# A change to a kernel

A Trainium2 kernel in raw Bass. Each change is traced through the code before it is run; then its result is given, and at the end why.

## The inputs

From the reference program:

~~~python
kernel_name = 'mk_flamingo_gated_d1_seqx_r4_c8a348'
~~~

The reference program's inputs, by name, type and shape:

~~~text
x: float32 [4, 512, 256]
ctx_1024: float32 [4, 512, 256]
g_xattn: float32 [1]
g_ffn: float32 [1]
L0_xattn_wq: float32 [1024, 256]
L0_xattn_wk: float32 [1024, 256]
L0_xattn_wv: float32 [1024, 256]
L0_xattn_wo: float32 [256, 1024]
L0_ffn_shared_up: float32 [2, 128, 256]
L0_ffn_shared_down: float32 [2, 256, 128]
L0_ffn_routed_up: float32 [16, 128, 256]
L0_ffn_routed_down: float32 [16, 256, 128]
L0_ffn_router_w: float32 [16, 256]
~~~

## The kernel

This version passes the check below. Parts that the changes do not touch are left out, as marked.

~~~python
from contextlib import ExitStack
import numpy as np
from concourse import mybir
F32 = mybir.dt.float32
F32R = mybir.dt.float32r
ALU = mybir.AluOpType
ACT = mybir.ActivationFunctionType
AX_X = mybir.AxisListType.X
P = 128
B, L, D = 4, 512, 256
H, DH, W = 16, 64, 64
QUAD = 32
ROPE_BASE = 10000.0
KC = D // P
TT = L // P
G = 4
GD = G * DH
GROUPS = H // G
UNITS = B * GROUPS
CHUNKS = UNITS * G
NS, NR, TOPK = 2, 16, 4
NE = NS + NR
SENT = 8 - TOPK
EPS = 1e-5
SCALE = float(DH) ** -0.5
MASKED = -1e30
PIECE = KC * D
WPIECES = 4 * GROUPS
RAW = 4
WARM_UP = 3
BUFS = 4
ORDER = [("k", 0), ("v", 0), ("q", 0), ("k", 1), ("q", 1), ("v", 1), ("q", 2), ("k", 2), ("v", 2), ("y", 0),
         ("q", 3), ("k", 3), ("v", 3), ("y", 1), ("y", 2), ("y", 3)]
PIECE_OF = {name: i for i, name in enumerate(ORDER)}
LO_ON_V = (0, 1, 2, 4, 6, 7, 8, 10, 12, 14, 16, 18, 20)
OPENED = 5
CLOSING = 61
WEIGHT_STEPS = {5: 9, 6: 10, 7: 11, 8: 12, 9: 13, 11: 14, 13: 15, 41: 16, 45: 17, 49: 18, 51: 19, 53: 20, 55: 21}
PRELOADED = 4
def products(stationary, moving):
    (sh, sl), (mh, ml) = stationary, moving
    return ((sh, mh), (sh, ml), (sl, mh))
def build(nc, x_d, ctx_d, gx_d, gf_d, w_d, e_d, rw_d, cos_d, sin_d, mask_d, ident_d, out_d):
    with ExitStack() as ctx:
        def sb(name, shape, dt=F32):
            return ctx.enter_context(nc.sbuf_tensor(name, shape, dt))
        def sem(name):
            return ctx.enter_context(nc.semaphore(name))
# ... lines 49 to 52 left out
        xTh = [sb(f"xTh{i}", [P, KC, L], F32R) for i in range(2)]
        xTl = [sb(f"xTl{i}", [P, KC, L], F32R) for i in range(2)]
        craw = sb("craw", [P, KC, L])
        cos = sb("cos", [P, L])
        sin = sb("sin", [P, L])
# ... lines 58 to 82 left out
        gate_bc = arena[:, 0:NR * L].rearrange("p (e n) -> p e n", e=NR)
# ... lines 84 to 86 left out
        pT = sb("pT", [P, 4, TT, P])
# ... lines 88 to 92 left out
        act_g = sneg_a[:, :, :, :].rearrange("p a t c -> p a (t c)")
        act_f = prob[:, :, :, :].rearrange("p a t c -> p a (t c)")
# ... lines 95 to 104 left out
        gT = craw[0:QUAD, 0, :]
        logits = craw[:, 1, 0:TT * QUAD].rearrange("p (t e) -> p t e", t=TT)
        gate = craw[:, 1, TT * QUAD:2 * TT * QUAD].rearrange("p (t e) -> p t e", t=TT)
        gT_d = nc.dram_tensor("gate_scratch", (B, NR, L), F32).ap()
        ring = [ctx.enter_context(nc.psum_tensor(f"ring{i}", [P, 2, L], F32)) for i in range(2)]
        psS = [ctx.enter_context(nc.psum_tensor(f"psS{i}", [P, TT, P], F32)) for i in range(2)]
        psT = ctx.enter_context(nc.psum_tensor("psT", [P, TT, P], F32))
        psO = ctx.enter_context(nc.psum_tensor("psO", [P, L], F32))
        in_x = [sem(f"in_x{b}") for b in range(B)]
        in_x0 = [sem(f"in_x0_{half}") for half in range(2)]
        in_ctx = sem("in_ctx")
        in_ctx0 = [sem(f"in_ctx0_{kc}") for kc in range(KC)]
        in_raw = [sem(f"in_raw{i}") for i in range(RAW)]
        in_ident, in_rope = sem("in_ident"), sem("in_rope")
        in_const = sem("in_const")
        idle_set = sem("idle_set")
        pool_init = sem("pool_init")
# ... lines 122 to 125 left out
        c_hi, c_lo = sem("c_hi"), sem("c_lo")
# ... lines 127 to 129 left out
        ln_norm = sem("ln_norm")
        xT_pe, xT_hi, xT_lo = sem("xT_pe"), sem("xT_hi"), sem("xT_lo")
# ... lines 132 to 139 left out
        p_pe, p_out = sem("p_pe"), sem("p_out")
        oT_pe, oT_hi, oT_lo = sem("oT_pe"), sem("oT_hi"), sem("oT_lo")
        y_pe, y_out = sem("y_pe"), sem("y_out")
        dve_link, pool_link = sem("dve_link"), sem("pool_link")
        r_pe, r_sub, r_exp = sem("r_pe"), sem("r_sub"), sem("r_exp")
        gT_out, gT_dram = sem("gT_out"), sem("gT_dram")
        xn_turned, x1_turned = sem("xn_turned"), sem("x1_turned")
        gate_in = [sem(f"gate_in{i}") for i in range(NR)]
        up_pe, f_gelu, f_mul = sem("up_pe"), sem("f_gelu"), sem("f_mul")
        f_hi, f_lo, down_pe = sem("f_hi"), sem("f_lo"), sem("down_pe")
        z_out, out_done = sem("z_out"), sem("out_done")
        def slot(i):
            return i if i < NE else i - NE
        def expert_piece(e):
            return WPIECES + e
# ... lines 155 to 185 left out
        experts = [(b, e) for b in range(B) for e in range(NE)]
        N = len(experts)
        after = {n: [] for n in range(N + 2)}
        for e in range(NS + PRELOADED, NE):
            after[e - PRELOADED].append(("w", expert_piece(e)))
        for b in range(B - 1):
            for e, kind in ((3, "stat"), (4, "norm_a"), (4, "norm_b")):
                after[b * NE + e].append((kind, B + b + 1))
            for quarter in range(4):
                after[b * NE + 5 + quarter].append(("turn", 4 * (b + 1) + quarter))
            for e, kind in ((9, "xhi"), (10, "xlo"), (11, "r"), (12, "rexp"), (13, "pick_a"), (14, "pick_b"),
                            (15, "gT")):
                after[b * NE + e].append((kind, b + 1))
            after[b * NE + 15] += [("spread", 4 * (b + 1) + quarter) for quarter in range(4)]
        for b in range(B):
            for quarter, e in enumerate((9, 12, 16, 17)):
                after[b * NE + e].append(("back", 4 * b + quarter))
            after[b * NE + NE + 1].append(("z", b))
        in_ring = ("xT", "q", "k", "v", "y", "r")
# ... lines 205 to 210 left out
        def banks(job):
            if job in ring_at:
                r = ring[ring_at[job] % 2]
                return [r[:, 0, :], r[:, 1, :]]
            return [psT[:, :, :].rearrange("p t c -> p (t c)"),
                    psO[:, :]]
        def both_banks(job):
            return ring[ring_at[job] % 2]
        def rotated(kind, u, pair=1):
            if kind == "k":
                return 2 * u + pair + 1
            return pair + 1 if u == 0 else u + 2
        def joined(kind, u, pair=1):
            return 2 * u + pair + 1 if kind == "k" or u < 2 else u + 3
        def rotations(kind, u):
            if kind == "k" or u == 0:
                return [(rotated(kind, u, pair), slice(pair, pair + 1)) for pair in range(2)]
            return [(rotated(kind, u), slice(0, 2))]
        def released(job):
            kind, n = job
            return {"xT": (xT_lo, n + 1), "q": (qk_mul[0], rotated("q", n)), "k": (qk_mul[1], rotated("k", n)),
                    "v": (v_out, n + 1), "y": (y_out, n + 1),
                    "r": (r_sub, n + 1)}[kind]
        def fillings(u):
            return u // 2 + 1
        def side(j):
            return 0 if j < B else (j - B) % 2
        def wait_w_lo(eng, i):
            on_v = sum(n <= i for n in LO_ON_V)
            if i in LO_ON_V:
                eng.wait_ge(w_lo_v, on_v)
            else:
                eng.wait_ge(w_lo_p, i + 1 - on_v)
        def wait_slot_free(eng, i):
            if i >= NE:
                kind, g = ORDER[slot(i)]
                eng.wait_ge(y_pe if kind == "y" else v_pe, (B - 1) * GROUPS + g + 1)
        def gated_parts(n):
            if n < NS:
                return xTh[1][:, n, :], xTl[1][:, n, :]
            return oTh[:, n % 2, :], oTl[:, n % 2, :]
        def sums(b, kc):
            if b % 2:
                return ring[1][:, kc, :]
            return psS[kc][:, :, :].rearrange("p t c -> p (t c)")
        def z_of(b):
            return x[:, b, :, :].rearrange("p t d -> p (t d)").rearrange("p (k n) -> p k n", k=KC)
# ... lines 258 to 260 left out
        def _(sp):
            def load_piece(i):
                if i >= RAW:
                    sp.wait_ge(w_hi, i - RAW + 1)
                    wait_w_lo(sp, i - RAW)
                src = w_d[i] if i < WPIECES else e_d[i - WPIECES]
                sp.dma_start(raw[:, i % RAW, :], src).then_inc(in_raw[i % RAW], 16)
            def load_ctx(b):
                sp.wait_ge(c_lo, b + 1)
                sp.dma_start(craw[:, :, :], ctx_d[b]).then_inc(in_ctx, 16)
            def shift_values(u):
                sp.wait_ge(v_out, u + 1)
                sp.dma_start(v_sh[W:P, u % 2, :, :], v_al[0:W, u % 2, :, :]).then_inc(v_in[u % 2], 16)
                sp.dma_start(v_sh[0:W, u % 2, 1:TT, :],
                             v_al[W:P, u % 2, 0:TT - 1, :]).then_inc(v_in[u % 2], 16)
            def spread_gates(n):
                b, quarter = divmod(n, 4)
                if quarter == 0:
                    sp.wait_ge(gT_out, b + 1)
                    sp.dma_start(gT_d[b], gT[0:NR, :]).then_inc(gT_dram, 16)
                    sp.wait_ge(gT_dram, 16 * (b + 1))
                for r in range(quarter * NR // 4, (quarter + 1) * NR // 4):
                    if b:
                        sp.wait_ge(f_mul, (b - 1) * NR + r + 1)
                    elif r == 0:
                        sp.wait_ge(qk_rot[0], joined("q", UNITS - 1))
                        sp.wait_ge(qk_rot[1], joined("k", UNITS - 1))
                    elif r == 4:
                        sp.wait_ge(s_pe, CHUNKS)
                        sp.wait_ge(s_exp, CHUNKS)
                    sp.dma_start(gate_bc[:, r, :],
                                 gT_d[b, r].partition_broadcast(P)).then_inc(gate_in[r], 16)
            load_piece(0)
            for kc in range(KC):
                sp.dma_start(craw[:, kc, :], ctx_d[0][:, kc, :]).then_inc(in_ctx0[kc], 16)
            for half in range(2):
                part = slice(2 * half, 2 * half + 2)
                sp.dma_start(x[:, 0, part, :], x_d[0][:, part, :]).then_inc(in_x0[half], 16)
            load_piece(1)
            sp.dma_start(ident[:, :], ident_d).then_inc(in_ident, 16)
            load_piece(2)
            sp.dma_start(cos[:, :], cos_d).then_inc(in_rope, 16)
            sp.dma_start(sin[:, :], sin_d).then_inc(in_rope, 16)
            load_piece(3)
            for dst, src in ((mask[:, :, :], mask_d), (rw[:, :, :], rw_d),
                             (gates_in[:, 0:1], gx_d.partition_broadcast(P)),
                             (gates_in[:, 1:2], gf_d.partition_broadcast(P))):
                sp.dma_start(dst, src).then_inc(in_const, 16)
            def store(b):
                for i in range(4):
                    part = slice(i % 2 * (L // 2), (i % 2 + 1) * (L // 2))
                    sp.wait_ge(z_out, 4 * b + i + 1)
                    sp.dma_start(out_d[b][:, i // 2, part], z_of(b)[:, i // 2, part]).then_inc(out_done, 16)
            def do(job):
                kind, n = job
                if kind == "w" and n + RAW < WPIECES + NE:
                    load_piece(n + RAW)
                elif kind == "q" and n % GROUPS == 0 and n // GROUPS + 1 < B:
                    b = n // GROUPS + 1
                    sp.dma_start(x[:, b, :, :], x_d[b]).then_inc(in_x[b], 16)
                    load_ctx(b)
                elif kind == "v":
                    shift_values(n)
                elif kind == "spread":
                    spread_gates(n)
                elif kind == "z":
                    store(n)
# ... lines 328 to 340 left out
        def _(pool):
            links = [0]
            def link(ins):
                links[0] += 1
                ins.then_inc(pool_link, 1)
                pool.wait_ge(pool_link, links[0])
# ... lines 347 to 352 left out
            def rotate_q(n):
                part = swap[:, 0, :, :]
                pool.wait_ge(qk_swap[0], rotated("q", n))
                link(pool.tensor_tensor(part, part, sin[:, :].unsqueeze(1).to_broadcast(part.shape),
                                        ALU.mult))
                pool.wait_ge(qk_mul[0], rotated("q", n))
                pool.tensor_tensor(qT[:, n % 2, :, :], qT[:, n % 2, :, :], part,
                                   ALU.add).then_inc(qk_rot[0], 1)
            def rotate_pair(i, n, pair):
                part = swap[:, i, pair, :]
                dst = (qT, kT)[i][:, n % 2, pair, W * i:W * i + L]
                pool.wait_ge(qk_swap[i], rotated("qk"[i], n, pair))
                link(pool.tensor_tensor(part, part, sin[:, :], ALU.mult))
                pool.wait_ge(qk_mul[i], rotated("qk"[i], n, pair))
                pool.tensor_tensor(dst, dst, part, ALU.add).then_inc(qk_rot[i], 1)
            def divide(c):
                pool.wait_ge(s_inv, c + 1)
                pool.tensor_tensor(prob[:, c % BUFS, :, :], prob[:, c % BUFS, :, :],
                                   rinv[:, c % BUFS, :].unsqueeze(2).to_broadcast([P, TT, P]),
                                   ALU.mult).then_inc(s_norm, 1)
            def do(job):
                kind, n = job
                if kind == "w" and n not in LO_ON_V:
                    pool.wait_ge(w_hi, n + 1)
                    pool.tensor_tensor(wl[:, slot(n), :], raw[:, n % RAW, :],
                                       wh[:, slot(n), :].bitcast(F32),
                                       ALU.subtract).then_inc(w_lo_p, 1)
                elif kind == "ctx":
                    pool.wait_ge(c_hi, n + 2)
                    pool.tensor_tensor(xTl[1][:, :, :], craw[:, :, :], xTh[1][:, :, :].bitcast(F32),
                                       ALU.subtract).then_inc(c_lo, 1)
                elif kind == "stat":
                    pool.wait_ge(ln_stat, n + 1)
                    if n:
                        pool.wait_ge(ln_norm, n)
                    power = pool.tensor_tensor(rstd[:, :], vare[:, :], mhalf[:, :], ALU.pow)
                    if n == 0:
                        power.then_inc(ln_rstd, 1)
                        return
                    link(power)
                    pool.tensor_tensor(shift[:, :], nmean[:, :], rstd[:, :], ALU.mult).then_inc(ln_rstd, 1)
            do(("stat", 0))
            pool.wait_ge(ln_norm, 1)
            do(("w", 3))
            pool.wait_ge(in_rope, 32)
            rotate_pair(1, 0, 0)
            rotate_pair(1, 0, 1)
            rotate_pair(0, 0, 0)
            rotate_pair(0, 0, 1)
# ... lines 402 to 427 left out
        def _(act):
            def round_bank_pair(dst, job, ready, done):
                act.wait_ge(ready, job[1] + 1)
                two = banks(job)
                if job in ring_at:
                    act.activation(dst[:, :, :], both_banks(job)[:, :, :], ACT.Copy).then_inc(done, 1)
                else:
                    act.activation(dst[:, 0, :], two[0], ACT.Copy)
                    act.activation(dst[:, 1, :], two[1], ACT.Copy).then_inc(done, 1)
            def gelu(n):
                act.wait_ge(up_pe, n + 1)
                if n >= 2:
                    act.wait_ge(f_lo, n - 1)
                act.activation(act_g[:, n % 2, :], ring[0][:, n % 2, :],
                               ACT.Gelu).then_inc(f_gelu, 1)
            def round_gated(n):
                b, e = experts[n]
                if e < NS:
                    act.wait_ge(f_gelu, n + 1)
                else:
                    act.wait_ge(f_mul, b * NR + e - NS + 1)
                if n < NS:
                    act.wait_ge(v_pe, UNITS)
                elif n < NS + 2:
                    act.wait_ge(y_pe, UNITS)
                else:
                    act.wait_ge(down_pe, KC * (n - 1))
                src = act_g if e < NS else act_f
                act.activation(gated_parts(n)[0], src[:, n % 2, :], ACT.Copy).then_inc(f_hi, 1)
            def expert(n):
                if 1 <= n <= N:
                    round_gated(n - 1)
                if n < N:
                    gelu(n)
            def do(job):
                kind, n = job
                if kind == "w":
                    act.wait_ge(in_raw[n % RAW], 16 * (n // RAW + 1))
                    wait_slot_free(act, n)
                    act.activation(wh[:, slot(n), :], raw[:, n % RAW, :], ACT.Copy).then_inc(w_hi, 1)
                elif kind == "ctx" and n == 0:
                    for kc in range(KC):
                        act.wait_ge(in_ctx0[kc], 16)
                        act.activation(xTh[1][:, kc, :], craw[:, kc, :], ACT.Copy).then_inc(c_hi, 1)
                elif kind == "ctx":
                    act.wait_ge(in_ctx, 16 * n)
                    act.wait_ge(v_pe, GROUPS * n)
                    act.activation(xTh[1][:, :, :], craw[:, :, :], ACT.Copy).then_inc(c_hi, 1)
                elif kind == "xT":
                    round_bank_pair(xTh[side(n)], job, xT_pe, xT_hi)
                elif kind == "v":
                    act.wait_ge(v_pe, n + 1)
                    if n >= 2:
                        act.wait_ge(oT_pe, 2 * (n - 1))
                        act.wait_ge(v_in[n % 2], 32 * (fillings(n) - 1))
                    act.activation(v_al[:, n % 2, :, :].rearrange("p t d -> p (t d)"),
                                   both_banks(job)[:, :, :].rearrange("p a n -> p (a n)"),
                                   ACT.Copy).then_inc(v_out, 1)
                elif kind == "expert":
                    expert(n)
                elif kind == "rexp":
                    act.wait_ge(r_sub, n + 1)
                    act.activation(lexp[:, :, :], lex[:, :, :], ACT.Exp).then_inc(r_exp, 1)
                elif kind == "xhi":
                    X = side(B + n)
                    act.wait_ge(xn_turned, 4 * n)
                    if n == 1:
                        act.wait_ge(down_pe, KC * NS)
                    else:
                        act.wait_ge(up_pe, NE * (n - 1))
                        act.wait_ge(r_pe, n - 1)
                    act.activation(xTh[X][:, :, :], xnT, ACT.Copy).then_inc(xT_hi, 1)
                elif kind in ("norm_a", "norm_b"):
                    normalise(n, kind)
            def normalise(j, kind):
                act.wait_ge(ln_rstd, j + 1)
                act.wait_ge(xT_pe, min(j, B + 1))
                if j > B + 1:
                    act.wait_ge(xn_turned, 4 * (j - B - 1))
                for t in range(TT // 2) if kind == "norm_a" else range(TT // 2, TT):
                    last = act.activation(xn[:, t, :], x[:, j % B, t, :], ACT.Identity,
                                          bias=shift[:, t:t + 1], scale=rstd[:, t:t + 1])
                if kind == "norm_b":
                    last.then_inc(ln_norm, 1)
            def softmax_numerator(c):
                act.wait_ge(s_max, c + 1)
                if c >= BUFS:
                    act.wait_ge(p_pe, c - BUFS + 1)
                for t in range(TT):
                    last = act.activation(prob[:, c % BUFS, t, :], sneg[c % BUFS][:, t, :], ACT.Exp,
                                          bias=nmax[:, c % 4, t:t + 1], scale=-1.0,
                                          accum_out=rsum[:, c % 4, t:t + 1])
                last.then_inc(s_exp, 1)
            def copy_transposed(c):
                act.wait_ge(p_pe, c + 1)
                if c >= 4:
                    act.wait_ge(oT_pe, c // 2 - 1)
                act.activation(pT[:, c % 4, :, :], psT[:, :, :], ACT.Copy).then_inc(p_out, 1)
            def round_att(p):
                act.wait_ge(oT_pe, p + 1)
                if p >= 2:
                    act.wait_ge(y_pe, p // 2)
                act.activation(oTh[:, p % 2, :], psO[:, :], ACT.Copy).then_inc(oT_hi, 1)
            for job in (("w", 0), ("ctx", 0), ("w", 1), ("w", 2), ("w", 3), ("xT", 0), ("w", 4), ("w", 5),
                        ("v", 0), ("w", 6)):
                do(job)
            act.wait_ge(in_const, consts)
            act.activation(tg[:, :], gates_in[:, :], ACT.Tanh).then_inc(tg_done, 1)
            act.activation(rw_parts[:, :, 0, :], rw[:, :, :], ACT.Copy).then_inc(rw_hi, 1)
            softmax_numerator(0)
            softmax_numerator(1)
# ... lines 539 to 584 left out
        def _(dve):
            links = [0]
            def link(ins):
                links[0] += 1
                ins.then_inc(dve_link, 1)
                dve.wait_ge(dve_link, links[0])
            def rest_bank_pair(dst, hi, job, hi_done, done):
                dve.wait_ge(hi_done, job[1] + 1)
                two = banks(job)
                if job in ring_at:
                    dve.tensor_tensor(dst[:, :, :], both_banks(job)[:, :, :], hi[:, :, :].bitcast(F32),
                                      ALU.subtract).then_inc(done, 1)
                else:
                    dve.tensor_tensor(dst[:, 0, :], two[0], hi[:, 0, :].bitcast(F32), ALU.subtract)
                    dve.tensor_tensor(dst[:, 1, :], two[1], hi[:, 1, :].bitcast(F32),
                                      ALU.subtract).then_inc(done, 1)
            def statistics(j):
                b = j % B
                if 1 <= j < B:
                    dve.wait_ge(in_x[b], 16)
                elif j:
                    dve.wait_ge(y_out, GROUPS * (b + 1))
                for t in range(TT):
                    if j == 0 and t % 2 == 0:
                        dve.wait_ge(in_x0[t // 2], 16)
                    last = dve.bn_stats(stats[:, t, :], x[:, b, t, :])
                link(last)
                for t in range(TT):
                    last = dve.bn_aggr(mv[:, t, :], stats[:, t, :])
                link(last)
                if j:
                    dve.tensor_scalar(nmean[:, :], mv[:, :, 0], -1.0, None, ALU.mult)
                dve.tensor_scalar(vare[:, :], mv[:, :, 1], EPS, None, ALU.add).then_inc(ln_stat, 1)
            def normalise_first():
                dve.wait_ge(ln_rstd, 1)
                for t in range(TT):
                    last = dve.tensor_scalar(xn[:, t, :], x[:, 0, t, :], mv[:, t, 0:1],
                                             rstd[:, t:t + 1], ALU.subtract, ALU.mult)
                last.then_inc(ln_norm, 1)
            def rotate(job, pair=None):
                kind, u = job
                i = "qk".index(kind)
                if u == 0:
                    dve.wait_ge(in_rope, 32)
                else:
                    dve.wait_ge(qk_rot[i], joined(kind, u - 1))
                if u >= 2:
                    dve.wait_ge(s_pe, G * (u - 1))
                dst = qT[:, u % 2, :, :] if kind == "q" else kT[:, u % 2, :, W:]
                for done, pairs in rotations(kind, u):
                    if pair is not None and pair != pairs.start:
                        continue
                    part = both_banks(job)[:, pairs, :]
                    dve.wait_ge(qk_pe[i], rotated("q", u, pairs.start) if u == 0 else u + 2)
                    dve.stream_shuffle(swap[:, i, pairs, :], part,
                                       [(lane + QUAD // 2) % QUAD for lane in range(QUAD)]
                                       ).then_inc(qk_swap[i], 1)
                    dve.tensor_tensor(dst[:, pairs, :], part,
                                      cos[:, :].unsqueeze(1).to_broadcast(part.shape),
                                      ALU.mult).then_inc(qk_mul[i], 1)
            def turn(dst, src, a):
                blocks = src[QUAD * a:QUAD * (a + 1), :, :].rearrange("p t (k c j) -> p t k c j", k=KC, c=4)
                for c in range(4):
                    to = dst[QUAD * c:QUAD * (c + 1), :, :].rearrange("p k (t a j) -> p t k a j", t=TT, a=4)
                    last = dve.transpose(to[:, :, :, a, :], blocks[:, :, :, c, :])
                return last
            def router(b):
                dve.wait_ge(r_pe, b + 1)
                if b == 0:
                    dve.wait_ge(c_lo, KC + B - 1)
                    dve.memset(gate[:, :, :], 0.0)
                by_tokens = banks(("r", b))[0][0:QUAD, :].rearrange("p (t a j) -> p t a j", t=TT, a=4)
                for a in range(4):
                    last = dve.transpose(logits[QUAD * a:QUAD * (a + 1), :, :], by_tokens[:, :, a, :])
                link(last)
                link(dve.tensor_tensor(lex[:, :, :], logits[:, :, 0:NR], logits[:, :, NR:], ALU.add))
                link(dve.tensor_reduce(lmax[:, :], lex[:, :, :], AX_X, ALU.max))
                dve.tensor_tensor(lex[:, :, :], lex[:, :, :],
                                  lmax[:, :].unsqueeze(2).to_broadcast([P, TT, NR]),
                                  ALU.subtract).then_inc(r_sub, 1)
            def pick_a(b):
                dve.wait_ge(r_exp, b + 1)
                link(dve.tensor_reduce(lsum[:, :], lexp[:, :, :], AX_X, ALU.add))
                link(dve.reciprocal(linv[:, :], lsum[:, :]))
                if b == 0:
                    dve.wait_ge(pool_init, 1)
                link(dve.tensor_tensor(pr[:, :, 0:NR], lexp[:, :, :],
                                       linv[:, :].unsqueeze(2).to_broadcast([P, TT, NR]), ALU.mult))
                for t in range(TT):
                    last = dve.max(top[:, t, :], pr[:, t, 0:NR])
                link(last)
            def pick_b(b):
                link(dve.memset(top[:, :, TOPK:8], -1.0))
                for t in range(TT):
                    last = dve.match_replace(rep[:, t, :], top[:, t, :], pr[:, t, :], -2.0)
                link(last)
                link(dve.scalar_tensor_tensor(gate[:, :, 0:NR], rep[:, :, 0:NR], -1.5, pr[:, :, 0:NR],
                                              ALU.is_lt, ALU.mult))
            def gated(n):
                b, e = experts[n]
                r = e - NS
                dve.wait_ge(f_gelu, n + 1)
                dve.wait_ge(gate_in[r], 16 * (b + 1))
                if b == 0 and r == 0:
                    dve.wait_ge(p_pe, CHUNKS)
                dve.wait_ge(f_hi, n - 1)
                dve.tensor_tensor(act_f[:, n % 2, :], act_g[:, n % 2, :], gate_bc[:, r, :],
                                  ALU.mult).then_inc(f_mul, 1)
            def rest_gated(n):
                b, e = experts[n]
                dve.wait_ge(f_hi, n + 1)
                hi, lo = gated_parts(n)
                src = act_g if e < NS else act_f
                dve.tensor_tensor(lo, src[:, n % 2, :], hi.bitcast(F32),
                                  ALU.subtract).then_inc(f_lo, 1)
            def expert(n):
                if 1 <= n <= N:
                    rest_gated(n - 1)
                if n < N and experts[n][1] >= NS:
                    gated(n)
            def do(job):
# ... lines 706 to 708 left out
                    dve.tensor_tensor(wl[:, slot(n), :], raw[:, n % RAW, :],
                                      wh[:, slot(n), :].bitcast(F32), ALU.subtract
                                      ).then_inc(w_lo_v, 1)
                elif kind == "ctx" and n == 0:
                    for kc in range(KC):
                        dve.wait_ge(c_hi, kc + 1)
                        dve.tensor_tensor(xTl[1][:, kc, :], craw[:, kc, :], xTh[1][:, kc, :].bitcast(F32),
                                          ALU.subtract).then_inc(c_lo, 1)
                elif kind == "stat":
                    statistics(n)
                elif (kind, n) == ("norm", 0):
                    normalise_first()
                elif kind == "xT":
                    rest_bank_pair(xTl[side(n)], xTh[side(n)], job, xT_hi, xT_lo)
                elif kind in "qk":
# ... lines 724 to 748 left out
                elif kind == "turn":
                    b, a = divmod(n, 4)
                    dve.wait_ge(ln_norm, B + b + 1)
                    if b == 1:
                        dve.wait_ge(oT_pe, CHUNKS // 2)
                    turn(xnT, xn, a).then_inc(xn_turned, 1)
                elif kind == "xlo":
                    X = side(B + n)
                    dve.wait_ge(xT_hi, B + n + 1)
                    dve.tensor_tensor(xTl[X][:, :, :], xnT, xTh[X][:, :, :].bitcast(F32),
                                      ALU.subtract).then_inc(xT_lo, 1)
                elif kind == "back":
                    b, a = divmod(n, 4)
                    dve.wait_ge(y_out, GROUPS * (b + 1))
                    if b == 0:
                        dve.wait_ge(oT_pe, CHUNKS // 2)
                    turn(x1T, x[:, b, :, :], a).then_inc(x1_turned, 1)
                elif kind == "expert":
                    expert(n)
                elif kind == "z":
                    dve.wait_ge(x1_turned, 4 * (n + 1))
                    for i in range(4):
                        kc, part = i // 2, slice(i % 2 * (L // 2), (i % 2 + 1) * (L // 2))
                        dve.wait_ge(down_pe, KC * (NE * (n + 1) - 1) + kc + 1)
                        dve.scalar_tensor_tensor(z_of(n)[:, kc, part], sums(n, kc)[:, part],
                                                 tg[:, 1:2], x1T[:, kc, part],
                                                 ALU.mult, ALU.add).then_inc(z_out, 1)
            def score_max(c):
                dve.wait_ge(s_pe, c + 1)
                if c == 0:
                    dve.wait_ge(in_const, consts)
                if c >= BUFS:
                    dve.wait_ge(s_exp, c - BUFS + 1)
                for t in range(TT):
                    last = dve.tensor_tensor_reduce(sneg[c % BUFS][:, t, :], psS[c % 2][:, t, :],
                                                    mask[:, min(t, 1), :], -SCALE, -MASKED * 1e3,
                                                    ALU.add, ALU.min, nmax[:, c % 4, t:t + 1])
                last.then_inc(s_max, 1)
            def invert(c):
                dve.wait_ge(s_exp, c + 1)
                if c >= BUFS:
                    dve.wait_ge(s_norm, c - BUFS + 1)
                dve.reciprocal(rinv[:, c % BUFS, :], rsum[:, c % BUFS, :]).then_inc(s_inv, 1)
            def rest_att(p):
                dve.wait_ge(oT_hi, p + 1)
                dve.tensor_tensor(oTl[:, p % 2, :], psO[:, :], oTh[:, p % 2, :].bitcast(F32),
                                  ALU.subtract).then_inc(oT_lo, 1)
            for job in (("w", 0), ("ctx", 0), ("stat", 0), ("w", 1), ("w", 2), ("norm", 0)):
                do(job)
            rotate(("k", 0), 0)
            do(("xT", 0))
            rotate(("k", 0), 1)
            do(("w", 4))
            rotate(("q", 0))
            rotate(("k", 1), 0)
# ... lines 804 to 820 left out
            for c, jobs in steps:
                if c == G + 3:
                    dve.wait_ge(rw_hi, 1)
                    dve.tensor_tensor(rw_parts[:, :, 1, :], rw[:, :, :],
                                      rw_parts[:, :, 0, :].bitcast(F32), ALU.subtract).then_inc(rw_lo, 1)
                if c % 2 == 0:
                    score_max(c)
                    score_max(c + 1)
                invert(c - 1)
                if c in attended:
                    rest_att(attended[c])
                for job in jobs:
                    do(job)
            invert(60)
            router(0)
            score_max(62)
            invert(61)
            rest_att(29)
            score_max(63)
            pick_a(0)
# ... lines 841 to 861 left out
        def _(pe):
            def product(out, stationary, moving, start=True, stop=True, check=False):
                n = len(stationary)
                for i, (s, m) in enumerate(zip(stationary, moving)):
                    for j, (a, b) in enumerate(products(s, m)):
                        last = pe.matmul(out, a, b, start=start and i == 0 and j == 0,
                                         stop=stop and i == n - 1 and j == 2,
                                         skip_group_check=check)
                return last
            def weights(i):
                pe.wait_ge(w_hi, i + 1)
                wait_w_lo(pe, i)
            def cols(i, a, n):
                return wh[:, slot(i), a:a + n], wl[:, slot(i), a:a + n]
            def keep_warm(count):
                bank = psS[0][:, :, :].rearrange("p t c -> p (t c)")
                for _ in range(count):
                    pe.matmul(bank, idle[:, 0:P], idle[:, :],
                              start=True, stop=True)
            def claim(job):
                if job == last_y:
                    pe.wait_ge(*released(ring_jobs[-1]))
                elif job in ring_at:
                    at = ring_jobs.index(job)
                    if at >= 2:
                        pe.wait_ge(*released(ring_jobs[at - 2]))
                elif job[0] == "r":
                    pe.wait_ge(p_out, CHUNKS)
                    pe.wait_ge(r_sub, job[1])
            def up(n):
                b, e = experts[n]
                i = expert_piece(e)
                if b == 0:
                    weights(i)
                if n < 2:
                    pe.wait_ge(*released(("r", 0)))
                else:
                    pe.wait_ge(f_gelu, n - 1)
                if e == 0:
                    pe.wait_ge(xT_lo, B + b + 1)
                X = side(B + b)
                product(ring[0][:, n % 2, :], [cols(i, kc * P, P) for kc in range(KC)],
                        [(xTh[X][:, kc, :], xTl[X][:, kc, :]) for kc in range(KC)]
                        ).then_inc(up_pe, 1)
            def down(n):
                b, e = experts[n]
# ... lines 908 to 919 left out
            def expert(n):
                if n < N - 1:
                    up(n)
                if n == N - 2:
                    up(n + 1)
                if n >= 4:
                    down(n - 2)
            def do(job):
# ... lines 928 to 941 left out
                elif kind in "qk":
# ... lines 943 to 949 left out
                    X = 0 if kind == "q" else 1
# ... lines 951 to 980 left out
                elif kind == "r":
                    pe.wait_ge(rw_lo, 1)
                    pe.wait_ge(xT_lo, B + n + 1)
                    X = side(B + n)
# ... lines 985 to 990 left out
            def scores(c):
                u, h = divmod(c, G)
                pe.wait_ge(qk_rot[0], joined("q", u, h // 2))
                pe.wait_ge(qk_rot[1], joined("k", u, h // 2))
                if c:
                    pe.wait_ge(s_max, c)
                for blk in range(L // W):
                    t, e = divmod(blk, 2)
                    for odd in range(2):
                        rows = slice(odd * DH, odd * DH + DH)
                        last = pe.matmul(psS[odd][e * W:(e + 1) * W, t, :],
                                         qT[rows, u % 2, h // 2, blk * W:(blk + 1) * W],
                                         kT[rows, u % 2, h // 2, blk * W:(blk + 2) * W],
                                         start=True, stop=True)
                        if blk == L // W - 1:
                            last.then_inc(s_pe, 1)
            def transpose_probs(c):
                pe.wait_ge(s_norm, c + 1)
                if c:
                    pe.wait_ge(p_out, c)
                for t in range(TT):
                    last = pe.transpose(psT[:, t, :], prob[:, c % BUFS, t, :], ident[:, :])
                last.then_inc(p_pe, 1)
            def values(p):
                u, pair = divmod(p, 2)
                pe.wait_ge(p_out, 2 * p + 2)
                if pair == 0:
                    pe.wait_ge(v_out, u + 1)
                    pe.wait_ge(v_in[u % 2], 32 * fillings(u))
                if p:
                    pe.wait_ge(oT_lo, p)
                else:
                    pe.wait_ge(pool_init, 1)
                for blk in range(L // W):
                    t, e = divmod(blk, 2)
                    v = v_al if e else v_sh
                    for h in range(2):
                        head = 2 * pair + h
                        last = pe.matmul(psO[h * DH:(h + 1) * DH, blk * W:(blk + 1) * W],
                                         v[:, u % 2, t, head * DH:(head + 1) * DH],
                                         pT[:, (2 * p + h) % 4, t, e * W:(e + 1) * W],
                                         start=True, stop=True)
                last.then_inc(oT_pe, 1)
            pe.wait_ge(idle_set, 1)
            keep_warm(WARM_UP)
            do(("k", 0))
            do(("v", 0))
            do(("xT", 0))
            keep_warm(1)
            do(("q", 0))
            do(("k", 1))
            scores(0)
# ... lines 1043 to 1084 left out
_OUT = ((B, L, D), "float32")
# ... lines 1086 to 1090 left out
    cos = np.ascontiguousarray(np.cos(ang).astype(np.float32))
    sin = np.sin(ang).astype(np.float32) * np.where(row % QUAD < QUAD // 2, -1, 1).astype(np.float32)[:, None]
# ... lines 1093 to 1097 left out
    return cos, np.ascontiguousarray(sin), mask, np.eye(P, dtype=np.float32)
def kernel(x, ctx_1024, g_xattn, g_ffn, L0_xattn_wq, L0_xattn_wk, L0_xattn_wv, L0_xattn_wo,
# ... lines 1100 to 1103 left out
    def a(v):
        return np.asarray(v)
# ... lines 1106 to 1119 left out
    cos, sin, mask, ident = tables()
# ... lines 1121 to 1124 left out
    args = [nc.dram_tensor(k, v.shape, F32, kind="ExternalInput").ap() for k, v in arrays.items()]
    args.append(nc.dram_tensor("out", (B, P, KC, L), F32, kind="ExternalOutput").ap())
# ... lines 1127 to 1130 left out
~~~

## The check

Each version is built for the chip and then run in the instruction-level simulator with its race detector on. The run must end, and the outputs must be finite and agree with the reference within bounds. A version can fail by a data race, a semaphore race, a deadlock, NaN or inf, wrong values, a read of memory that it has not written, or a refusal by the build. The simulator fills memory that was never written with NaN and refuses most reads of bytes that still belong to an earlier tile.

## Change 1, to the kernel above

~~~diff
--- before.py
+++ after.py
@@ -27,12 +27,12 @@
 PIECE = KC * D
 WPIECES = 4 * GROUPS
 RAW = 4
-WARM_UP = 3
+WARM_UP = 5
 BUFS = 4
 ORDER = [("k", 0), ("v", 0), ("q", 0), ("k", 1), ("q", 1), ("v", 1), ("q", 2), ("k", 2), ("v", 2), ("y", 0),
          ("q", 3), ("k", 3), ("v", 3), ("y", 1), ("y", 2), ("y", 3)]
 PIECE_OF = {name: i for i, name in enumerate(ORDER)}
-LO_ON_V = (0, 1, 2, 4, 6, 7, 8, 10, 12, 14, 16, 18, 20)
+LO_ON_V = (0, 2, 4, 6, 7, 8, 10, 12, 14, 16, 18, 20)
 OPENED = 5
 CLOSING = 61
 WEIGHT_STEPS = {5: 9, 6: 10, 7: 11, 8: 12, 9: 13, 11: 14, 13: 15, 41: 16, 45: 17, 49: 18, 51: 19, 53: 20, 55: 21}
@@ -115,7 +115,7 @@
         in_ctx = sem("in_ctx")
         in_ctx0 = [sem(f"in_ctx0_{kc}") for kc in range(KC)]
         in_raw = [sem(f"in_raw{i}") for i in range(RAW)]
-        in_ident, in_rope = sem("in_ident"), sem("in_rope")
+        in_ident, in_cos, in_sin = sem("in_ident"), sem("in_cos"), sem("in_sin")
         in_const = sem("in_const")
         idle_set = sem("idle_set")
         pool_init = sem("pool_init")
@@ -191,14 +191,18 @@
         for b in range(B - 1):
             for e, kind in ((3, "stat"), (4, "norm_a"), (4, "norm_b")):
                 after[b * NE + e].append((kind, B + b + 1))
-            for quarter in range(4):
-                after[b * NE + 5 + quarter].append(("turn", 4 * (b + 1) + quarter))
-            for e, kind in ((9, "xhi"), (10, "xlo"), (11, "r"), (12, "rexp"), (13, "pick_a"), (14, "pick_b"),
-                            (15, "gT")):
+            if b == 0:
+                after[7].append(("xT", B + 1))
+            else:
+                for quarter in range(4):
+                    after[b * NE + 5 + quarter].append(("turn", 4 * (b + 1) + quarter))
+                after[b * NE + 9].append(("xhi", b + 1))
+                after[b * NE + 10].append(("xlo", b + 1))
+            for e, kind in ((11, "r"), (12, "rexp"), (13, "pick_a"), (14, "pick_b"), (15, "gT")):
                 after[b * NE + e].append((kind, b + 1))
             after[b * NE + 15] += [("spread", 4 * (b + 1) + quarter) for quarter in range(4)]
-        for b in range(B):
-            for quarter, e in enumerate((9, 12, 16, 17)):
+        for b, slots in enumerate(((9, 11, 16, 17), (2, 11, 16, 17), (2, 11, 16, 17), (3, 5, 7, 9))):
+            for quarter, e in enumerate(slots):
                 after[b * NE + e].append(("back", 4 * b + quarter))
             after[b * NE + NE + 1].append(("z", b))
         in_ring = ("xT", "q", "k", "v", "y", "r")
@@ -290,17 +294,17 @@
                         sp.wait_ge(s_exp, CHUNKS)
                     sp.dma_start(gate_bc[:, r, :],
                                  gT_d[b, r].partition_broadcast(P)).then_inc(gate_in[r], 16)
+            for half in range(2):
+                part = slice(2 * half, 2 * half + 2)
+                sp.dma_start(x[:, 0, part, :], x_d[0][:, part, :]).then_inc(in_x0[half], 16)
             load_piece(0)
             for kc in range(KC):
                 sp.dma_start(craw[:, kc, :], ctx_d[0][:, kc, :]).then_inc(in_ctx0[kc], 16)
-            for half in range(2):
-                part = slice(2 * half, 2 * half + 2)
-                sp.dma_start(x[:, 0, part, :], x_d[0][:, part, :]).then_inc(in_x0[half], 16)
             load_piece(1)
+            sp.dma_start(cos[:, :], cos_d).then_inc(in_cos, 16)
             sp.dma_start(ident[:, :], ident_d).then_inc(in_ident, 16)
+            sp.dma_start(sin[:, :], sin_d).then_inc(in_sin, 16)
             load_piece(2)
-            sp.dma_start(cos[:, :], cos_d).then_inc(in_rope, 16)
-            sp.dma_start(sin[:, :], sin_d).then_inc(in_rope, 16)
             load_piece(3)
             for dst, src in ((mask[:, :, :], mask_d), (rw[:, :, :], rw_d),
                              (gates_in[:, 0:1], gx_d.partition_broadcast(P)),
@@ -392,10 +396,10 @@
                     link(power)
                     pool.tensor_tensor(shift[:, :], nmean[:, :], rstd[:, :], ALU.mult).then_inc(ln_rstd, 1)
             do(("stat", 0))
-            pool.wait_ge(ln_norm, 1)
+            do(("w", 1))
+            pool.wait_ge(in_sin, 16)
+            rotate_pair(1, 0, 0)
             do(("w", 3))
-            pool.wait_ge(in_rope, 32)
-            rotate_pair(1, 0, 0)
             rotate_pair(1, 0, 1)
             rotate_pair(0, 0, 0)
             rotate_pair(0, 0, 1)
@@ -436,8 +440,11 @@
                     act.activation(dst[:, 1, :], two[1], ACT.Copy).then_inc(done, 1)
             def gelu(n):
                 act.wait_ge(up_pe, n + 1)
-                if n >= 2:
+                if n >= 2 and experts[n - 2][1] < NS:
                     act.wait_ge(f_lo, n - 1)
+                elif n >= 2:
+                    b, e = experts[n - 2]
+                    act.wait_ge(f_mul, b * NR + e - NS + 1)
                 act.activation(act_g[:, n % 2, :], ring[0][:, n % 2, :],
                                ACT.Gelu).then_inc(f_gelu, 1)
             def round_gated(n):
@@ -452,8 +459,8 @@
                     act.wait_ge(y_pe, UNITS)
                 else:
                     act.wait_ge(down_pe, KC * (n - 1))
-                src = act_g if e < NS else act_f
-                act.activation(gated_parts(n)[0], src[:, n % 2, :], ACT.Copy).then_inc(f_hi, 1)
+                src = act_g[:, n % 2, :] if e < NS else act_f[:, n % 4, :]
+                act.activation(gated_parts(n)[0], src, ACT.Copy).then_inc(f_hi, 1)
             def expert(n):
                 if 1 <= n <= N:
                     round_gated(n - 1)
@@ -490,20 +497,17 @@
                     act.activation(lexp[:, :, :], lex[:, :, :], ACT.Exp).then_inc(r_exp, 1)
                 elif kind == "xhi":
                     X = side(B + n)
-                    act.wait_ge(xn_turned, 4 * n)
-                    if n == 1:
-                        act.wait_ge(down_pe, KC * NS)
-                    else:
-                        act.wait_ge(up_pe, NE * (n - 1))
-                        act.wait_ge(r_pe, n - 1)
+                    act.wait_ge(xn_turned, 4 * (n - 1))
+                    act.wait_ge(up_pe, NE * (n - 1))
+                    act.wait_ge(r_pe, n - 1)
                     act.activation(xTh[X][:, :, :], xnT, ACT.Copy).then_inc(xT_hi, 1)
                 elif kind in ("norm_a", "norm_b"):
                     normalise(n, kind)
             def normalise(j, kind):
                 act.wait_ge(ln_rstd, j + 1)
-                act.wait_ge(xT_pe, min(j, B + 1))
-                if j > B + 1:
-                    act.wait_ge(xn_turned, 4 * (j - B - 1))
+                act.wait_ge(xT_pe, min(j, B + 2))
+                if j > B + 2:
+                    act.wait_ge(xn_turned, 4 * (j - B - 2))
                 for t in range(TT // 2) if kind == "norm_a" else range(TT // 2, TT):
                     last = act.activation(xn[:, t, :], x[:, j % B, t, :], ACT.Identity,
                                           bias=shift[:, t:t + 1], scale=rstd[:, t:t + 1])
@@ -528,7 +532,7 @@
                 if p >= 2:
                     act.wait_ge(y_pe, p // 2)
                 act.activation(oTh[:, p % 2, :], psO[:, :], ACT.Copy).then_inc(oT_hi, 1)
-            for job in (("w", 0), ("ctx", 0), ("w", 1), ("w", 2), ("w", 3), ("xT", 0), ("w", 4), ("w", 5),
+            for job in (("w", 0), ("ctx", 0), ("w", 1), ("xT", 0), ("w", 2), ("w", 3), ("w", 4), ("w", 5),
                         ("v", 0), ("w", 6)):
                 do(job)
             act.wait_ge(in_const, consts)
@@ -615,17 +619,22 @@
                 if j:
                     dve.tensor_scalar(nmean[:, :], mv[:, :, 0], -1.0, None, ALU.mult)
                 dve.tensor_scalar(vare[:, :], mv[:, :, 1], EPS, None, ALU.add).then_inc(ln_stat, 1)
-            def normalise_first():
+            def normalise_first(half):
                 dve.wait_ge(ln_rstd, 1)
-                for t in range(TT):
+                for t in range(2 * half, 2 * half + 2):
                     last = dve.tensor_scalar(xn[:, t, :], x[:, 0, t, :], mv[:, t, 0:1],
                                              rstd[:, t:t + 1], ALU.subtract, ALU.mult)
-                last.then_inc(ln_norm, 1)
+                if half:
+                    last.then_inc(ln_norm, 1)
+            def rest_ctx(kc):
+                dve.wait_ge(c_hi, kc + 1)
+                dve.tensor_tensor(xTl[1][:, kc, :], craw[:, kc, :], xTh[1][:, kc, :].bitcast(F32),
+                                  ALU.subtract).then_inc(c_lo, 1)
             def rotate(job, pair=None):
                 kind, u = job
                 i = "qk".index(kind)
                 if u == 0:
-                    dve.wait_ge(in_rope, 32)
+                    dve.wait_ge(in_cos, 16)
                 else:
                     dve.wait_ge(qk_rot[i], joined(kind, u - 1))
                 if u >= 2:
@@ -687,15 +696,14 @@
                 dve.wait_ge(gate_in[r], 16 * (b + 1))
                 if b == 0 and r == 0:
                     dve.wait_ge(p_pe, CHUNKS)
-                dve.wait_ge(f_hi, n - 1)
-                dve.tensor_tensor(act_f[:, n % 2, :], act_g[:, n % 2, :], gate_bc[:, r, :],
+                dve.tensor_tensor(act_f[:, n % 4, :], act_g[:, n % 2, :], gate_bc[:, r, :],
                                   ALU.mult).then_inc(f_mul, 1)
             def rest_gated(n):
                 b, e = experts[n]
                 dve.wait_ge(f_hi, n + 1)
                 hi, lo = gated_parts(n)
-                src = act_g if e < NS else act_f
-                dve.tensor_tensor(lo, src[:, n % 2, :], hi.bitcast(F32),
+                src = act_g[:, n % 2, :] if e < NS else act_f[:, n % 4, :]
+                dve.tensor_tensor(lo, src, hi.bitcast(F32),
                                   ALU.subtract).then_inc(f_lo, 1)
             def expert(n):
                 if 1 <= n <= N:
@@ -709,15 +717,8 @@
                     dve.tensor_tensor(wl[:, slot(n), :], raw[:, n % RAW, :],
                                       wh[:, slot(n), :].bitcast(F32), ALU.subtract
                                       ).then_inc(w_lo_v, 1)
-                elif kind == "ctx" and n == 0:
-                    for kc in range(KC):
-                        dve.wait_ge(c_hi, kc + 1)
-                        dve.tensor_tensor(xTl[1][:, kc, :], craw[:, kc, :], xTh[1][:, kc, :].bitcast(F32),
-                                          ALU.subtract).then_inc(c_lo, 1)
                 elif kind == "stat":
                     statistics(n)
-                elif (kind, n) == ("norm", 0):
-                    normalise_first()
                 elif kind == "xT":
                     rest_bank_pair(xTl[side(n)], xTh[side(n)], job, xT_hi, xT_lo)
                 elif kind in "qk":
@@ -749,8 +750,6 @@
                 elif kind == "turn":
                     b, a = divmod(n, 4)
                     dve.wait_ge(ln_norm, B + b + 1)
-                    if b == 1:
-                        dve.wait_ge(oT_pe, CHUNKS // 2)
                     turn(xnT, xn, a).then_inc(xn_turned, 1)
                 elif kind == "xlo":
                     X = side(B + n)
@@ -793,11 +792,16 @@
                 dve.wait_ge(oT_hi, p + 1)
                 dve.tensor_tensor(oTl[:, p % 2, :], psO[:, :], oTh[:, p % 2, :].bitcast(F32),
                                   ALU.subtract).then_inc(oT_lo, 1)
-            for job in (("w", 0), ("ctx", 0), ("stat", 0), ("w", 1), ("w", 2), ("norm", 0)):
-                do(job)
+            do(("stat", 0))
+            do(("w", 0))
+            rest_ctx(0)
+            normalise_first(0)
+            rest_ctx(1)
+            normalise_first(1)
             rotate(("k", 0), 0)
+            rotate(("k", 0), 1)
             do(("xT", 0))
-            rotate(("k", 0), 1)
+            do(("w", 2))
             do(("w", 4))
             rotate(("q", 0))
             rotate(("k", 1), 0)
@@ -826,15 +830,18 @@
                 if c % 2 == 0:
                     score_max(c)
                     score_max(c + 1)
-                invert(c - 1)
+                if c < CLOSING - 1:
+                    invert(c - 1)
                 if c in attended:
                     rest_att(attended[c])
                 for job in jobs:
+                    if (c, job[0]) == (CLOSING - 2, "xT"):
+                        invert(CLOSING - 2)
                     do(job)
             invert(60)
             router(0)
+            invert(61)
             score_max(62)
-            invert(61)
             rest_att(29)
             score_max(63)
             pick_a(0)
@@ -885,8 +892,11 @@
                     at = ring_jobs.index(job)
                     if at >= 2:
                         pe.wait_ge(*released(ring_jobs[at - 2]))
+                elif job[0] == "xT" and job[1]:
+                    pe.wait_ge(p_out, CHUNKS)
+                    pe.wait_ge(oT_lo, CHUNKS // 2)
                 elif job[0] == "r":
-                    pe.wait_ge(p_out, CHUNKS)
+                    pe.wait_ge(xT_lo, B + 2)
                     pe.wait_ge(r_sub, job[1])
             def up(n):
                 b, e = experts[n]
@@ -1034,9 +1044,8 @@
             pe.wait_ge(idle_set, 1)
             keep_warm(WARM_UP)
             do(("k", 0))
+            do(("xT", 0))
             do(("v", 0))
-            do(("xT", 0))
-            keep_warm(1)
             do(("q", 0))
             do(("k", 1))
             scores(0)
~~~

### Trace

1. Hunks in order.
- `WARM_UP` 3→5 (psS[0]); piece 1 leaves `LO_ON_V` (w_lo_v, w_lo_p).
- `in_rope` splits into `in_cos`, `in_sin`.
- `after`: batch 1 gets ("xT",5) in place of turn/xhi/xlo; "back" slots move (x1T).
- SP: opening loads reordered.
- Pool: w1 added, the `ln_norm` wait dropped, w3 moved.
- ACT: `gelu` waits on `f_mul` for routed experts; act_f slot becomes `n % 4`; xhi and `normalise` counts shift by one batch; xT0 comes before w2.
- DVE: `normalise_first(half)`, `rest_ctx`, `in_cos`; `gated` loses `f_hi`; "turn" loses `oT_pe`; opening reordered; `invert(59)`, `invert(61)` move.
- PE: `claim` for "xT" and "r"; xT0 before v0.

2. Low-part counts. Pool order is 1, 3, 5, 9; DVE order is 0, 2, 4, 6. For i=1, on_v=1, so w_lo_p≥1. For i=3, on_v=2, w_lo_p≥2. For i=5, on_v=3, ≥3. For i=2, w_lo_v≥2. Each count matches its producer's order. The pool subtraction is the printed SBUF branch, behind `w_hi` ≥ 2.

3. Can the opening deadlock? `ORDER`: piece 0=k0, 1=v0, 2=q0. PE k0 needs w0 and c_lo≥2; DVE gives these after stat0, with ACT's w0 and ctx0 free of DVE. PE xT0 needs ln_norm≥1, from `normalise_first(1)`; ln_rstd comes from pool's stat0. ACT's xT0 copy waits xT_pe≥1, which needs no later ACT job. DVE `rotate(("k",0), 0/1)` waits qk_pe[1] 1, 2. PE v0 needs pool's w1. ACT w4 needs `load_piece(4)`, behind w_hi≥1, w_lo_v≥1. No cycle is in the printed lines. Which banks xT0 uses is set in lines 205 to 210, left out.

4. `in_cos` and `in_sin` each carry one DMA of 16. DVE reads only cos behind `in_cos` ≥16; pool reads sin behind `pool.wait_ge(in_sin, 16)`. The single `ln_norm` increment on half 1 covers half 0 by DVE's FIFO queue (the Trainium skill, "PSUM — Partial Sum Buffer", gives VectorE a strict FIFO).

5. Does act_g get overwritten early? `gelu(n)` writes slot n%2. If expert n-2 is routed, its only act_g reader is `gated(n-2)`, which raises f_mul to b·16+e-1. n=4: expert 2, f_mul≥1. n=18: expert (0,16), f_mul≥15. n=71: (3,15), 48+14=62. For shared experts `f_lo` ≥ n-1 covers `rest_gated(n-2)`, which itself waited f_hi. Both readers are covered.

6. act_f now has four slots: `prob` is indexed `c % BUFS`, BUFS=4, each TT·P=512 wide. `gated(n)` overwrites what `round_gated(n-4)` and `rest_gated(n-4)` read. `expert(n)` on DVE runs `rest_gated(n-1)` first, with `dve.wait_ge(f_hi, n)`, which is stronger than the removed wait. The DVE read at n-4: `gelu(n)`→`up_pe` n+1. For n from 6 to 70 PE `expert(n-1)` runs `down(n-3)` before `up(n)`, and for n up to 71 `round_gated(n-1)` waits down_pe ≥ 2(n-2), that is down(n-3) complete if downs count in order, which consumed the low part of n-3. So `f_hi` ≥ n follows f_lo ≥ n-2. The waits of `down` are left out. Slots 2, 3 are first written at n=2, 3, behind `p_pe` ≥ CHUNKS.

7. Counts for xn_turned. Turns now exist for batches 2, 3 only. xhi n=2 waits 4, n=3 waits 8. `normalise` j=5 waits xT_pe≥5, j=6 waits min(6,6)=6, met by ("xT",5); j=7 waits xT_pe≥6 and xn_turned≥4. xT_hi: jobs 0..5 give 6, xhi(2) gives 7, and xlo waits B+2+1=7. `up(18)` waits xT_lo≥6. The numbers agree. The dropped `oT_pe` wait belonged to b=1, which has no turn; `ln_norm` ≥7 at b=2 follows xT_pe≥6, itself behind `oT_lo` ≥32.

8. PSUM for ("xT",5). If the job lies outside `ring_at`, `banks` gives psT and psO. The claim waits p_out≥64 (last `copy_transposed`) and oT_lo≥32 (last `rest_att`, after `round_att`). DVE's read waits xT_hi≥6, so ACT and DVE do not meet on a bank. r(1) writes psT behind `pe.wait_ge(xT_lo, B + 2)`; r(2), r(3) behind r_sub. The `up` and `down` banks are ring[0], ring[1], psS, none of them psT or psO.

9. Who protects xTh[1] when ("xT",5) writes it? side(5)=1. `gated_parts(0)` and `(1)` are `xTh[1][:, n, :], xTl[1][:, n, :]`, read by PE in down(0), down(1) and by DVE in `rest_gated(0/1)`. The old writer, xhi n=1, had `act.wait_ge(down_pe, KC * NS)`; the change removes it, and `round_bank_pair` waits only xT_pe≥6. The suspicion: the write overtakes down(0) or down(1).
- ACT runs the job after `expert(7)`, which holds `round_gated(6)`: down_pe ≥ 2·5=10, five downs complete.
- PE's `expert` issues down(n-2) only for n≥4, so down(0), down(1) sit elsewhere, in lines left out. The passing formula 2(n-1) at n=4 is 6, and must cover down(2), reader of oTh slot 0: three downs. With down(2) among the first three and the old `KC * NS`=4 standing for the shared pair, the count order is 0, 1, 2. Ten then covers both.
- Matmuls complete in program order (the Trainium skill, "TensorE: Matmul & The Clock Gate"), so xT_pe≥6, issued after `expert(7)`, also follows every earlier down.
DVE's xTl[1] write follows xT_hi≥6 and inherits the order. The suspicion closes on `act.wait_ge(down_pe, KC * (n - 1))`.

10. Cycle around ("xT",5)? PE needs ln_norm≥6 from ACT's norm at slot 4, which waits xT_pe≥5 only. ACT needs `up(7)`, issued before. DVE's rest at slot 7 waits ACT, whose `expert(7)` needs f_mul≥5 from `gated(6)` and f_mul≥4: both earlier on DVE. No loop.

11. "back" slots. z(b) runs at 18b+19, i.e. slot 1 of batch b+1. back(b+1, quarter 0) runs at slot 2, or slot 3 for b+1=3, so after z(b) in DVE order, and overwrites x1T that z(b) read. For batch 1: `expert(19)`, z(0), `expert(20)` = `rest_gated(19)` only plus `gated(20)`, then the turn. Before the change the gap was wider, but the relation is the same: a same-engine write after a read on the in-order queue, with DVE instructions between; the stale-read warning in the Trainium skill, "VectorE: DVE Perf Modes", concerns read-after-write. A semaphore chain also exists: `gated(20)` increments follow z's, yet no wait on `z_out` precedes the turn at 20, whereas at slot 9 waits on f_hi passed through `rest_gated` completions later than z. At slot 20, `gated(20)` waits f_gelu≥21; `gelu(20)` waits f_lo≥19, from `rest_gated(18)` in `expert(19)`, before z(0). So no semaphore chain covers z(0)→back(4); only DVE's FIFO order does. For batch 3 at slot 3, `gelu(57)` waits f_lo≥56, `rest_gated(55)`, which follows z(2): chained. Does x1T alias xnT? Lines 95 to 104 are left out. back reads x[:, b] before z(b) overwrites it, behind x1_turned ≥ 4(b+1); stat(B+b) only reads.

12. `invert`. `c < 60` guards the top call; `invert(59)` goes before the xT job at step 59. If steps end at 59, invert(58) runs at the top, 59 once, then 60: s_inv stays in order. If c=60 exists, its call is skipped, with the same result; steps are left out. `invert(59)` waits s_exp≥60, needing s_max≥60 from step 58, already issued. `invert(61)` waits s_exp≥62, needing `score_max(61)`; it now precedes `score_max(62)`, which exp(61) does not need. ACT reaching exp(61) could depend on DVE's later `rest_att(29)` through `round_att(30)`; that ACT order is left out.

13. Weighing. Counts in steps 2 and 7 agree, and no printed cycle was found. The riskiest new access is ACT's write of xTh[1] in ("xT",5), closed by `act.wait_ge(down_pe, KC * (n - 1))` in `round_gated(6)`. Second is the early back turn over x1T after z, ordered only by DVE's queue; a detector demanding a semaphore there would report a race. The forecast is a pass, with a data race the likeliest alternative.

Verdict before the run: it passes the check (chance of passing: 62 in 100).

### Result

The version failed with a data race.

~~~text
RaceCondition: Single-core race (core 0)
WRITE(pT) without proper synchronization with prior op READ(pT) which is DVE instruction #909, but this WRITE is only synchronized with DVE instructions through #908.
Prior Instruction I-3400 : DVE TensorScalarPtr wait:S[down_pe]>=35 out=[dt.float32@x_set:[[4096, 128], [1, 256]]] in=[dt.float32@psS0_set:[[512, 128], [1, 256]], dt.float32@tg_set+1:[[2, 128], [1, 1]], dt.float32@pT_set+1024:[[2048, 128], [1, 256]]] op0=AluOpType.mult reverse0=False op1=AluOpType.add reverse1=False apply_transpose=False is_tensor_scalar_addr=False is_scalar_tensor_tensor=True is_tensor_tensor_scan=False negate_second_output=False  update:S[z_out]++1
Current Instruction I-3413 : DVE StreamTranspose wait:S[y_out]>=8 out=[dt.float32@pT_set+1024:[[2048, 32], [128, 4], [512, 2], [1, 32]]] in=[dt.float32@x_set+1024:[[4096, 32], [128, 8], [1, 32]]] 
~~~

## Trying a fix

Step 11 found this: I-3400 is z(0)'s first part (`down_pe`>=35), reading x1T at `pT_set+1024`. I-3413 is back(4), now at slot 20 (`y_out`>=8), overwriting it. Coverage stops at #908, before #909. Waiting on `z_out` >= 4·b before each later batch's quarter 0 supplies the order.

~~~diff
--- before.py
+++ after.py
@@ -762,4 +762,6 @@
                     if b == 0:
                         dve.wait_ge(oT_pe, CHUNKS // 2)
+                    if b and a == 0:
+                        dve.wait_ge(z_out, 4 * b)
                     turn(x1T, x[:, b, :, :], a).then_inc(x1_turned, 1)
                 elif kind == "expert":
~~~

Each z(b) raises `z_out` four times, so z(0), z(1), z(2) bring it to 4, 8, 12, the counts that back(4), back(8), back(12) now require. All are issued earlier on DVE, at slots 19, 37, 55 against 20, 38, 57, so no deadlock follows. Later quarters inherit the order. The remaining risk is a second fault behind the first, in the new `act_f` slots or the batch 2 and 3 turns; their printed chains hold, so a pass is likely. Chance of passing: 88 in 100.

The patched version passed the check.

The run confirms that `z_out` >= 4·b closes the reported pair. It tests no hunk alone, and the patched version was not run on a chip. The patch cures the fault: quarter 0 overwrites columns that all four parts of z(b-1) read, so the full count is needed. Batch 2 is mended by the same line; for batch 3 the wait repeats an order already there. The DVE loop that runs `expert(n)` and then the jobs of `after[n]` is in lines left out; the slot numbers given for the patch and for `gelu(27)` rest on that order.

## Why change 1 failed

By the message's rule, DVE queue order alone does not place a write after an earlier DVE read; a wait or an explicit drain must. Before the change `gelu(27)` waited `f_lo` ≥ 26, raised after z(0), and `gated(27)` waited for that `gelu` by `f_gelu` ≥ 28, which protected the turn at `after[27]`.

Harm on a chip is not settled: the runs were in the simulator, and the stale read that step 11 cites is a read-after-write, while this pair is a write after a read.

The trace in hindsight. Step 11 found the pair, with correct counts: "So no semaphore chain covers z(0)→back(4); only DVE's FIFO order does." Step 13 then ranked it second and forecast a pass, taking queue order as enough for a same-engine write after a read.

Two sentences of step 11 are false. "The relation is the same" is contradicted by the printed `act.wait_ge(f_lo, n - 1)` of the passing kernel. "A semaphore chain also exists" is wrong for batch 1: no DVE wait before the turn depends on the increments of `gated(20)`. Batch 2, also at slot 2, was not counted through. In step 10 the word "only" is wrong too: the norm at slot 4 also waits `ln_rstd` ≥ 6, which comes from the stat at slot 3 and closes no loop.

Steps 6 and 9 closed on semaphore waits. Step 11 had such a chain for batch 3, and its lack for batch 1 should have decided the forecast. The first-ranked risk, the xTh[1] write, is untouched by the repair, and the patched version passed.

To carry over. When a change moves a DVE write closer behind a DVE read of the same buffer, find the latest DVE increment that the waits of the writer, and of the DVE instructions before it, depend on. Check, for every batch, that it is raised by the last read or by a compute instruction after it. If the new position has only queue order, expect the race detector to report it.
